# A change to a kernel

A Trainium2 kernel in raw Bass. Each change is traced through the code before it is run; then its result is given, and at the end why.

## The inputs

From the reference program:

~~~python
kernel_name = 'mk_early_fusion_d1_tok_img512_r4_1567cb'
~~~

The reference program's inputs, by name, type and shape:

~~~text
x: float32 [64, 3, 224, 224]
txt: float32 [64, 32, 128]
L0_tok_conv_w: float32 [768, 128]
L0_tok_conv_b: float32 [128]
L0_tok_cls_token: float32 [1, 1, 128]
L0_tok_pos_embed: float32 [1, 197, 128]
L0_tok_ln1_w: float32 [4, 128]
L0_tok_ln1_b: float32 [4, 128]
L0_tok_qkv_w: float32 [4, 128, 384]
L0_tok_qkv_b: float32 [4, 384]
L0_tok_proj_w: float32 [4, 128, 128]
L0_tok_proj_b: float32 [4, 128]
L0_tok_ln2_w: float32 [4, 128]
L0_tok_ln2_b: float32 [4, 128]
L0_tok_fc1_w: float32 [4, 128, 256]
L0_tok_fc1_b: float32 [4, 256]
L0_tok_fc2_w: float32 [4, 256, 128]
L0_tok_fc2_b: float32 [4, 128]
L0_tok_norm_w: float32 [128]
L0_tok_norm_b: float32 [128]
L0_attn_conv_w: float32 [128, 1, 4]
L0_attn_conv_b: float32 [128]
L0_attn_q_w: float32 [128, 128]
L0_attn_mem_w1: float32 [128, 128]
L0_attn_mem_w2: float32 [128, 128]
L0_attn_eta_w1: float32 [128, 128]
L0_attn_eta_w2: float32 [128, 128]
L0_attn_alpha_w1: float32 [128, 128]
L0_attn_alpha_w2: float32 [128, 128]
L0_ffn_gate_w: float32 [128, 16]
L0_ffn_w1: float32 [16, 128, 512]
L0_ffn_b1: float32 [16, 512]
L0_ffn_w2: float32 [16, 512, 128]
L0_ffn_b2: float32 [16, 128]
L0_ffn_sw1: float32 [128, 512]
L0_ffn_sb1: float32 [512]
L0_ffn_sw2: float32 [512, 128]
L0_ffn_sb2: float32 [128]
~~~

## The kernel

This version passes the check below. Parts that the changes do not touch are left out, as marked.

~~~python
from contextlib import ExitStack
import concourse.bass as bass
from concourse import mybir
F32 = mybir.dt.float32
BF16 = mybir.dt.bfloat16
I32 = mybir.dt.int32
U32 = mybir.dt.uint32
ALU = mybir.AluOpType
ACT = mybir.ActivationFunctionType
AX = mybir.AxisListType
B, D, HEADS, HD = 64, 128, 8, 16
DEPTH, HID = 4, 256
NTOK = 197
TC = 99
TB = 2 * TC
PAIRS = B // 2
PW = 2 * TB
KC = 3 * 16 * 16 // 128
TXT = 32
L = NTOK + TXT
T = B * L
EPS = 1e-5
# ... lines 23 to 25 left out
def wait(eng, sem, value):
    if isinstance(value, int) and value <= 0:
        return
    eng.wait_ge(sem, value)
# ... lines 30 to 55 left out
class Sems:
    def __init__(self, nc, ctx, names):
        self.nc, self.all = nc, {}
        for n in names.split():
            self.all[n] = ctx.enter_context(nc.semaphore(n))
    def __getitem__(self, name):
        return self.all[name]
    def clear(self):
        nums = sorted(s.num for s in self.all.values())
        first = nums[0]
        for a, b in zip(nums, nums[1:] + [None]):
            if b != a + 1:
                self.nc.gpsimd.sem_clear(range(first, a + 1))
                first = b
        self.nc.all_engine_barrier()
# ... lines 71 to 88 left out
TURNED_PART, MAXED_PART = 1, 2
NORM_AT = (1, 6, 11, 16, 21, 26)
NORMED = len(NORM_AT)
def layers_phase(nc, g, A):
    with ExitStack() as ctx:
# ... lines 94 to 100 left out
        def sb(name, shape, dt=F32):
            return ctx.enter_context(nc.sbuf_tensor("a_" + name, shape, dt))
# ... lines 103 to 106 left out
        stats, mv, ve, rstd = sb("stats", [TC, 4, 6]), sb("mv", [TC, 4, 2]), sb("ve", [TC, 4]), sb("rstd", [TC, 4])
# ... lines 108 to 117 left out
        ident = sb("ident", [TC, TC], BF16)
        rec = sb("rec", [TC, 16])
        shared = sb("shared", [128, 3 * 2 * KC * TB + KC * D + 4 * D + 2 * PW])
        def places(shapes, at=0):
# ... lines 122 to 140 left out
        e_ve, e_rstd, e_shift = (sb(f"e_{n}", [TC, 4, 1]) for n in ("ve", "rstd", "shift"))
        S = ctx.enter_context(nc.psum_tensor("a_S", [128, 2, 512], F32))
        St = ctx.enter_context(nc.psum_tensor("a_St", [128, 2, 512], F32))
        O, M0, M1, M2 = (ctx.enter_context(nc.psum_tensor(n, [128, 512], F32)) for n in ("a_O", "a_M0", "a_M1", "a_M2"))
# ... lines 145 to 209 left out
        with nc.Block() as block:
# ... lines 211 to 567 left out
            def _(pool):
# ... lines 569 to 638 left out
                def norm(n, part):
# ... lines 640 to 647 left out
                    if part == 5:
                        wait(pool, s["e_xw"], n + 1)
                        rows = g.h[0:TC, 4 * n:4 * n + 4, :]
# ... lines 651 to 654 left out
            def _(dve):
# ... lines 656 to 704 left out
                def attn(l, i, p, even, live, y):
                    nxt, then, last = live(1), live(2), live(-1)
                    def bn(t0):
# ... lines 708 to 795 left out
                def norm(n, part):
# ... lines 797 to 813 left out
                    if part == 5:
                        wait(dve, s["e_xn"], n + 1)
                        wait(dve, s["e_norm"], 16)
                        rows = g.h[0:TC, 4 * n:4 * n + 4, :]
# ... lines 818 to 821 left out
def vit(nc, g, A, ctx):
    g.ident = ctx.enter_context(nc.sbuf_tensor("ident", [128, 128], F32))
    g.neg_half = ctx.enter_context(nc.sbuf_tensor("neg_half", [128, 1], F32))
    g.eps = ctx.enter_context(nc.sbuf_tensor("eps", [128, 1], F32))
    g.h = ctx.enter_context(nc.sbuf_tensor("h", [128, 2 * B, D], F32))
    g.all_mean = ctx.enter_context(nc.sbuf_tensor("all_mean", [128, 128], F32))
# ... lines 828 to 830 left out
def lay_out(np, x, p):
    f = {k: np.asarray(v) for k, v in p.items()}
    xp = np.asarray(x).reshape(B, 3, 14, 16, 14, 16).transpose(0, 1, 3, 5, 2, 4).reshape(B, KC, 128, 196)
    X = np.zeros((B, 128, KC, TB), np.float32)
# ... lines 835 to 839 left out
    rows = np.concatenate([f["cls_token"].reshape(1, D), np.repeat(f["conv_b"][None], NTOK - 1, 0)])
# ... lines 841 to 843 left out
    return {
# ... lines 845 to 850 left out
        "norm": np.repeat(np.stack([f["norm_w"], f["norm_b"]])[None], TC, 0),
        "ident": np.eye(128, dtype=np.float32),
    }
TL = 115
WL = 2 * L
# ... lines 856 to 874 stand in the diff
        gel, arg = ([[sb(f"{n}{p}{k}", [D, WL]) for k in range(2)] for p in range(2)] for n in ("gel", "arg"))
        Tp, Cp = (ctx.enter_context(nc.psum_tensor(n, [128, 512], F32)) for n in ("f_T", "f_C"))
        Up, Zp = ([ctx.enter_context(nc.psum_tensor(f"f_{n}{k}", [128, 512], F32)) for k in range(2)] for n in "UZ")
        txt_in, sent = ([s[f"f_{n}{p}"] for p in range(4)] for n in ("txt", "out"))
        rows = [TC, TC - 1, TC, TC - 1, 2 * TXT]
        def live(n):
            return 0 <= n < PAIRS
        def normed(n, t):
            return g.h[0:TC, 4 * n + t, :] if n < NORMED and t < 4 else y[n % 4][:, t, :]
        def xc(n):
            return g.xT[:, n * WL:(n + 1) * WL]
        with nc.Block() as block:
            @block.sync
            def _(sp):
                for dst, src, sem in ((taps, "taps", "f_taps"), (gate_w, "gate_w", "f_gate_w")):
# ... lines 890 to 893 left out
                for i in range(-LAST, PAIRS):
# ... lines 895 to 900 left out
                    if live(n):
                        wait(sp, s["f_y"], n + 1 - NORMED)
                        for t in range(4):
                            row = n * WL + (t // 2) * L + (t % 2) * TC
                            sp.dma_start(g.hcat[row:row + rows[t], :],
                                         normed(n, t)[0:rows[t]]).then_inc(sent[n % 4], 16)
                for p in range(4):
                    sp.wait_ge(sent[p], 16 * PAIRS)
                sp.wait_ge(s["f_txt"], 16)
            @block.tensor
            def _(pe):
                def down(n):
                    for k in range(2):
                        wait(pe, s["f_gelu"], 2 * n + k + 1)
                        wait(pe, s["f_arg"], 2 * n - 1 + k)
                        nc.tensor.matmul(Zp[k][:, 0:WL], gate_w[:, 2 * k + 1, :], gel[n % 2][k][:],
# ... lines 917 to 947 stand in the diff
                        down(i - 2)
                    if live(i + 1):
                        conv(i + 1)
# ... lines 951 to 955 left out
            def _(act):
                def gelu(n):
                    for k in range(2):
                        wait(act, s["f_up"], 2 * n + k + 1)
                        wait(act, s["f_down"], 2 * n - 3 + k)
                        nc.scalar.activation(gel[n % 2][k][:], Up[k][:, 0:WL], ACT.Gelu).then_inc(s["f_gelu"], 1)
                def normalise(n):
                    wait(act, s["f_shift"], n + 1 - NORMED)
                    wait(act, s["f_z"], n - 3)
                    wait(act, sent[n % 4], 64 * (n // 4))
                    for t in range(4):
# ... lines 967 to 1001 stand in the diff
                    for k in range(2):
                        wait(pool, s["f_tanh"], 2 * n + k + 1)
                        wait(pool, s["f_sum"], 2 * n - 1 + k)
# ... lines 1005 to 1019 stand in the diff
                                            norm[:, 1, :].unsqueeze(1).to_broadcast([TC, 4, D]),
# ... lines 1021 to 1058 stand in the diff
                    wait(dve, s["f_y"], n + 1 - NORMED)
                    wait(dve, txt_in[n % 4], 16 * (n // 4 + 1))
                    wait(dve, s["f_aggr2"], n)
                    for t in range(5):
                        bn = nc.vector.bn_stats(stats2[:, t, :], normed(n, t))
# ... lines 1064 to 1095 stand in the diff
                    nc.vector.tensor_tensor(arg[n % 2][k][:], Zp[k][:, 0:WL], xc(n), ALU.add).then_inc(s["f_arg"], 1)
                for p in range(4):
                    nc.vector.memset(y[p][:, 4, :], 0.0).then_inc(s["f_set"], 1)
                for p in range(2):
# ... lines 1100 to 1131 stand in the diff
        s = Sems(nc, ctx, "g_sum g_set g_mean g_scan g_pair")
        def sb(name, shape, dt=F32):
            return ctx.enter_context(nc.sbuf_tensor("g_" + name, shape, dt))
        mean, zero, one_step = sb("mean", [128, 2, L]), sb("zero", [128, L]), sb("one", [128, 2, L])
# ... lines 1136 to 1169 left out
def memory_phase(nc, g, A):
    with ExitStack() as ctx:
        s = Sems(nc, ctx, "y_load y_set y_xc y_q y_sq y_max y_rinv y_qn y_qT y_q2 y_up y_gelu y_g2 y_down y_hc0 y_hc1 "
                 "y_pre y_h2 y_stats y_aggr y_ve y_rstd y_zn y_zout0 y_zout1 y_turned y_zs y_zst y_logit y_lg")
        def sb(name, shape, dt=F32):
            return ctx.enter_context(nc.sbuf_tensor("y_" + name, shape, dt))
        w = sb("w", [D, 3, D])
        router = sb("router", [D, 16])
        xc = [sb(f"xc{p}", [D, WL + 1]) for p in range(2)]
        junk, ss, rinv = sb("junk", [TL, 4, D]), sb("ss", [TL, 4]), sb("rinv", [TL, 4])
# ... lines 1180 to 1185 left out
        stats, mv, ve, rstd = sb("stats", [TL, 4, 6]), sb("mv", [TL, 4, 2]), sb("ve", [TL, 4]), sb("rstd", [TL, 4])
# ... lines 1187 to 1193 left out
        rows = [TL, TL - 1, TL, TL - 1]
        cols = [(t // 2) * L + (t % 2) * TL for t in range(4)]
        with nc.Block() as block:
# ... lines 1197 to 1320 left out
            def _(dve):
# ... lines 1322 to 1326 left out
                def body(i, p, live):
# ... lines 1328 to 1334 left out
                    if live(1):
# ... lines 1336 to 1341 left out
                        for t in range(4):
                            bn = nc.vector.bn_stats(stats[:, t, :], g.h[0:TL, bass.ds((i + 1) * 4 + t, 1), :]
# ... lines 1344 to 1347 left out
                        for t in range(4):
                            bn = nc.vector.bn_aggr(mv[:, t, :], stats[:, t, :])
# ... lines 1350 to 1375 left out
                run_pairs(dve, body, 3)
        s.clear()
E = 16
CAP = T // E
# ... lines 1380 to 1386 stand in the diff
GROUPS = [[0], [1], [2, 3], [4, 5, 6, 7], [8, 9, 10, 11, 12, 13, 14, 15]]
XROWS, XCOLS = [120, 112, 112, 114], [0, 120, 232, 344]
XL = 120
SLOTS = WL + XCOLS[3] + XL
# ... lines 1391 to 1401 stand in the diff
                 "bounds hot found local inside placed token turned copied y done0 done1 "
                 + " ".join(f"x{e}{m}" for e in range(E) for m in range(2)))
        W = T // 8
        def sb(name, shape, dt=F32):
            return ctx.enter_context(nc.sbuf_tensor("z_" + name, shape, dt))
        sw1, sw2, sb1 = sb("sw1", [D, EH]), sb("sw2", [128, 4, D]), sb("sb1", [128, 4])
        sb2 = sb("sb2", [TL, D])
# ... lines 1409 to 1414 left out
        run64 = prob_run[0:B, :].bitcast(BF16).rearrange("p (e n) -> p e n", n=RUN)
        runx = sb("runx", [128, 8, RUN], BF16)
        wide = sb("wide", [128, 2 * W])
        gt, tie = wide[:, 0:W], wide[:, W:2 * W]
        first, last = sb("first", [B, E]), sb("last", [B, E])
        by_eighth = wide[0:TL, 0:2 * B * E].rearrange("p (c q k e) -> p c q k e", c=2, q=8, k=8)
        run = sb("run", [128, W])
# ... lines 1422 to 1428 stand in the diff
        old = g.h[:].rearrange("p t d -> p (t d)")
        def reuse(pair, pairs, parts=128):
            return old[0:parts, pair * 512:(pair + pairs) * 512]
        tokens_of = [old] * 9 + [g.xT[:]] * (E - 9)
        x = [tokens_of[e][0:XL, (e % 9) * 8 * ROW:(e % 9 + 1) * 8 * ROW].rearrange("p (k n) -> p k n", n=ROW)
             for e in range(E)]
        ew1 = [reuse(21 + p, 1) for p in range(2)]
# ... lines 1436 to 1438 left out
        eb2 = g.xT[0:XL, 18 * WL:18 * WL + E * D].rearrange("p (e d) -> p e d", d=D)
        U = [ctx.enter_context(nc.psum_tensor(f"z_U{n}", [128, 512], F32)) for n in range(4)]
        O = [ctx.enter_context(nc.psum_tensor(f"z_O{p}", [128, 512], F32)) for p in range(2)]
        X, C = (ctx.enter_context(nc.psum_tensor(n, [128, 512], F32)) for n in ("z_X", "z_C"))
        fail = X[:, 0:1].bitcast(I32)
        summed, sent = [s["sum0"], s["sum1"]], [s["sent0"], s["sent1"]]
        ew, done = [s["ew0"], s["ew1"]], [s["done0"], s["done1"]]
# ... lines 1446 to 1456 left out
        def expert_of(n):
            return n - FIRST_EXPERT if 0 <= n - FIRST_EXPERT < E else None
        with nc.Block() as block:
            @block.sync
# ... lines 1461 to 1467 stand in the diff
                for c in range(2):
                    n = TL - c
                    sp.dma_start(g.table[:, D:ROW].rearrange("(b l) e -> l b e", l=L)[c * TL:c * TL + n],
                                 g.logits[0:n, c]).then_inc(s["table"], 16)
                sp.wait_ge(s["t_final"], 3)
                def write(n):
                    for e in GROUPS[n]:
                        sp.dma_start(g.counts[e].rearrange("(k b) n -> k (b n)", k=8),
                                     runx[e::E].rearrange("p b n -> p (b n)")).then_inc(save[n], 16)
# ... lines 1477 to 1499 left out
            def _(pe):
                def up(n, parts=range(4)):
                    u = n - PAIRS
                    if u >= 0:
                        wait(pe, ew[u // 2 % 2], 32 * (u // 4 + 1))
                        wait(pe, s["copied"], u + 1)
                    for k in parts:
                        wait(pe, s["gelu"], 4 * (n - 1) + k + 1)
                        if u < 0:
                            w, m = sw1, g.xT[:, n * WL:(n + 1) * WL]
                        else:
                            w, m = ew1[u // 2 % 2], eT[u % 2][:, 0:WL]
                        nc.tensor.matmul(U[k][:, 0:WL], w[:, k * 128:(k + 1) * 128], m, start=True,
                                         stop=True).then_inc(s["up"], 1)
                def down(n, tiles=range(4)):
                    u = n - PAIRS
                    w = sw2 if u < 0 else ew2[u // 2 % 2]
                    rows, cols = (TL, COLS) if u < 0 else (XL, XCOLS)
                    wait(pe, summed[n % 2], n // 2)
                    wait(pe, s["gelu"], 4 * (n + 1))
                    for t in tiles:
                        to = O[n % 2][0:rows, t * D:(t + 1) * D]
# ... lines 1522 to 1535 left out
                def turn_prob(k):
                    wait(pe, s["r_prob"], 2)
                    for q in (2 * k, 2 * k + 1):
                        for c in range(2):
                            n, at = TL - c, q % 2 * L + c * TL
                            mm = nc.tensor.transpose((X, C, O[0], O[1])[k][:, at:at + n],
                                                     by_eighth[0:n, c, q].rearrange("p k e -> p (k e)"),
                                                     g.ident[0:n, 0:n])
                    mm.then_inc(s["r_turn"], 1)
                def count(k):
                    wait(pe, s["t_count"], k + 1)
                    wait(pe, s["t_step"], k)
# ... lines 1548 to 1567 stand in the diff
                up(0)
                turned = found = 0
                for n in range(PAIRS + UNITS):
# ... lines 1571 to 1579 left out
                    if len(bits) == 2:
                        up(n + 1, range(2))
                        count(bits[0])
                        up(n + 1, range(2, 4))
                        down(n, range(1))
                        count(bits[1])
# ... lines 1586 to 1600 stand in the diff
                    down(n, range(2))
                    if n == LAST_BIT + 1:
                        pe.wait_ge(s["t_step"], BITS)
                        pe.wait_ge(s["t_pref"], 1)
                        nc.tensor.matmul(C[:, 0:1], same[:], n_gt[:], start=True, stop=False)
                        nc.tensor.matmul(C[:, 0:1], ahead[:], run[:, W - 1:W], start=False, stop=True).then_inc(s["t_off"], 1)
                    if n == LAST_BIT + 2:
# ... lines 1608 to 1617 stand in the diff
                    u = n - PAIRS
                    for k in range(4):
                        wait(act, s["up"], 4 * n + k + 1)
                        wait(act, s["down"], n - 1)
                        bias = sb1[:, k:k + 1] if u < 0 else eb1[:, u // 2, k:k + 1]
                        nc.scalar.activation(gel[n % 2][:, k, 0:WL], U[k][:, 0:WL], ACT.Gelu_apprx_tanh,
                                             bias=bias).then_inc(s["gelu"], 1)
                def copy_x(u):
                    wait(act, s["turned"], u + 1)
                    wait(act, s["up"], 4 * (PAIRS + u - 1))
# ... lines 1628 to 1630 left out
                def send(n):
                    p = n % 2
                    act.wait_ge(summed[p], n // 2 + 1)
                    rows = out[n * WL:(n + 1) * WL, :].rearrange("(b l) d -> l b d", b=2)
# ... lines 1635 to 1652 left out
            def _(pool):
                def gather(e, rounds=range(4)):
                    if e < 9:
                        wait_summed(pool, ((e + 1) * 8 * ROW - 1) // 512)
                    else:
                        wait(pool, s["up"], 4 * (((e - 8) * 8 * ROW - 1) // WL + 1))
                    for r in rounds:
                        wait(pool, s["token"], 4 * e + r + 1)
                        for t in range(2):
                            k = 2 * r + t
                            n = XL
                            nc.gpsimd.indirect_dma_start(
                                out=x[e][0:n, k, :], out_offset=None, in_=g.table[:, :],
                                in_offset=bass.IndirectOffsetOnAxis(g.token[0:n, e, k:k + 1].bitcast(U32), 0))\
                                .then_inc(x_in[e][r // 2], 16)
# ... lines 1668 to 1684 left out
                pool.wait_ge(s["load"], 112)
                for n in range(PAIRS):
                    wait_summed(pool, n // 2 - 1)
                    h2 = g.h[0:TL, 4 * n:4 * n + 4, :]
                    nc.gpsimd.tensor_tensor(h2, h2, sb2[:].unsqueeze(1).to_broadcast([TL, 4, D]),
                                            ALU.add).then_inc(s["bias"], 1)
                pool.wait_ge(s["table"], 32)
                for e in range(AHEAD):
                    gather(e)
                for p in range(2):
# ... lines 1695 to 1702 stand in the diff
            def _(dve):
                def total_of(n):
                    u = n - PAIRS
                    p = n % 2
                    wait(dve, s["down"], n + 1)
                    if u < 0:
                        wait(dve, sent[p], 32 * (n // 2))
                        wait(dve, s["bias"], n + 1)
                        nc.vector.tensor_tensor(ys[p][:], O[p][0:TL, :].rearrange("p (t d) -> p t d", t=4),
                                                g.h[0:TL, 4 * n:4 * n + 4, :], ALU.add).then_inc(summed[p], 1)
# ... lines 1713 to 1773 left out
                    nc.vector.tensor_copy(runx[:, :, BLK], before[:]).then_inc(s["t_final"], 1)
                    dve.wait_ge(s["t_final"], 2)
                    nc.vector.tensor_tensor(runx[:, :, BLK + 2], before[:], runx[:, :, BLK], ALU.subtract).then_inc(s["t_final"], 1)
                def one_hot(e):
                    n = group[e]
                    es = GROUPS[n]
                    if e == es[0]:
                        dve.wait_ge(back[n], 16 * len(es))
                        at = slice(es[0], es[-1] + 1)
                        nc.vector.tensor_tensor(first[:, at], run64[:, at, BLK], run64[:, at, BLK + 2],
                                                ALU.add).then_inc(s["bounds"], 1)
                        dve.wait_ge(s["bounds"], 2 * n + 1)
                        nc.vector.tensor_tensor(last[:, at], first[:, at], run64[:, at, BLK - 1],
                                                ALU.add).then_inc(s["bounds"], 1)
                        dve.wait_ge(s["bounds"], 2 * n + 2)
                    nc.vector.tensor_scalar(hot[e % 2], order[:], first[:, e:e + 1], None,
                                            ALU.is_ge).then_inc(s["hot"], 1)
                    dve.wait_ge(s["hot"], 2 * e + 1)
# ... lines 1792 to 1811 stand in the diff
                nc.vector.memset(zero[:], 0.0).then_inc(s["t_set"], 1)
                def wide_b(a):
                    return a.unsqueeze(2).to_broadcast([TL, B, E])
                for c in range(2):
                    lg = g.logits[:, c]
                    nc.vector.tensor_reduce(mx[:, c, :], lg, AX.X, ALU.max).then_inc(s["r_max"], 1)
                    dve.wait_ge(s["r_max"], c + 1)
                    nc.vector.tensor_tensor(lg, lg, wide_b(mx[:, c, :]), ALU.subtract).then_inc(s["r_sub"], 1)
# ... lines 1820 to 1837 left out
                for n in range(PAIRS + UNITS):
                    bits, e = bits_of(n), expert_of(n)
                    for k in bits:
                        settle(k)
                        if k + 1 < BITS:
                            search(k + 1)
                        else:
# ... lines 1845 to 1864 stand in the diff
def constants(np):
    p = np.arange(128)
    same = (p[:, None] % E == p[None, :] % E).astype(np.float32)
    first = np.array([m * WL + c for m in range(2) for c in XCOLS])
    return {
# ... lines 1870 to 1876 stand in the diff
    return {
        "txt": np.asarray(txt).reshape(B * TXT, D),
        "taps": np.ascontiguousarray(np.concatenate([a["conv_w"][:, 0, :], a["conv_b"][:, None]], 1)),
        "gate_w": np.ascontiguousarray(np.stack([a["eta_w1"], a["eta_w2"], a["alpha_w1"], a["alpha_w2"]], 1)),
# ... lines 1881 to 1888 left out
def build(nc, A, out):
    with ExitStack() as ctx:
        g = Core()
        vit(nc, g, A, ctx)
        g.xT = ctx.enter_context(nc.sbuf_tensor("xT", [D, T], F32))
        g.logits = ctx.enter_context(nc.sbuf_tensor("logits", [TL, 2, B, E], F32))
        g.token = ctx.enter_context(nc.sbuf_tensor("token", [XL, E, 8], I32))
# ... lines 1896 to 1907 left out
def kernel(x, txt, **params):
# ... lines 1909 to 1911 left out
    def part(prefix):
# ... lines 1913 to 1916 left out
    A = {k: nc.dram_tensor(f"in_{k}", v.shape, mybir.dt.from_np(v.dtype), kind="ExternalInput").ap()
# ... lines 1918 to 1922 left out
~~~

## The check

Each version is built for the chip and then run in the instruction-level simulator with its race detector on. The run must end, and the outputs must be finite and agree with the reference within bounds. A version can fail by a data race, a semaphore race, a deadlock, NaN or inf, wrong values, a read of memory that it has not written, or a refusal by the build. The simulator fills memory that was never written with NaN and refuses most reads of bytes that still belong to an earlier tile.

## Change 1, to the kernel above

~~~diff
--- before.py
+++ after.py
@@ -856,19 +856,18 @@
 def fuse_phase(nc, g, A):
     LAST = 7
     with ExitStack() as ctx:
-        s = Sems(nc, ctx, "f_taps f_gate_w f_txt f_set f_diag f_centred "
+        s = Sems(nc, ctx, "f_taps f_gate_w f_txt f_set f_diag "
                  + " ".join(f"f_txt{p} f_out{p}" for p in range(4)) +
-                 " f_stats f_aggr f_ve f_rstd f_shift f_xn f_xw f_y f_stats2 f_aggr2 f_ve2 f_rstd2 "
-                 "f_z f_turned f_zT f_conv f_xc f_up f_gelu f_down f_arg f_tanh f_sum")
+                 " f_stats f_aggr f_ve f_rstd f_shift f_xn f_xw f_y f_stats2 f_aggr2 f_ve2 f_rstd2 f_shift2 "
+                 "f_z f_turned f_zT f_first f_conv f_xc f_up f_gelu f_down f_arg f_tanh f_sum")
         def sb(name, shape, dt=F32):
             return ctx.enter_context(nc.sbuf_tensor("f_" + name, shape, dt))
         taps, gate_w, norm = sb("taps", [D, 5]), sb("gate_w", [D, 4, D]), g.norm
-        centre, tap_diag, diag = sb("centre", [D, D]), sb("tap_diag", [D, 4, D]), sb("diag", [D, 4, D])
+        diag = sb("diag", [D, 3, D])
         stats, stats2 = sb("stats", [TC, 4, 6]), sb("stats2", [TC, 5, 6])
-        mv, ve, rstd, shift = ([sb(f"{n}{p}", [TC, 4, w]) for p in range(2)]
-                               for n, w in (("mv", 2), ("ve", 1), ("rstd", 1), ("shift", 1)))
-        mv2, ve2 = sb("mv2", [TC, 5, 2]), sb("ve2", [TC, 5, 1])
-        rstd2 = [sb(f"rstd2{p}", [TC, 5, 1]) for p in range(2)]
+        mv, mv2 = sb("mv", [TC, 4, 2]), sb("mv2", [TC, 5, 2])
+        ve, nm, rstd, shift = ([sb(f"{n}{p}", [TC, 4, 1]) for p in range(2)] for n in ("ve", "nm", "rstd", "shift"))
+        ve2, nm2, rstd2, shift2 = ([sb(f"{n}2{p}", [TC, 5, 1]) for p in range(2)] for n in ("ve", "nm", "rstd", "shift"))
         y = [sb(f"y{p}", [TC, 5, D]) for p in range(4)]
         z = [sb(f"z{p}", [TC, 5, D]) for p in range(2)]
         zT = [sb(f"zT{p}", [D, 2, L + 3]) for p in range(2)]
@@ -917,31 +916,29 @@
                                          start=True, stop=True).then_inc(s["f_down"], 1)
                 def conv(n):
                     if n == 0:
-                        pe.wait_ge(s["f_diag"], 6)
+                        pe.wait_ge(s["f_diag"], 3)
                     wait(pe, s["f_zT"], n + 1)
                     wait(pe, s["f_xc"], n)
-                    for k in range(4):
+                    for k in range(3):
                         mm = nc.tensor.matmul(Cp[:, 0:WL].rearrange("p (b l) -> p b l", b=2), diag[:, k, :],
-                                              zT[n % 2][:, :, k:k + L], start=(k == 0), stop=(k == 3))
+                                              zT[n % 2][:, :, k:k + L], start=(k == 0), stop=(k == 2))
                     mm.then_inc(s["f_conv"], 1)
                 def turn(n):
                     wait(pe, s["f_z"], n + 1)
                     wait(pe, s["f_zT"], n)
+                    wait(pe, s["f_first"], n)
                     for t in range(4):
-                        at = (t // 2) * NTOK + (t % 2) * TC
+                        at = (t // 2) * L + (t % 2) * TC
                         nc.tensor.transpose(Tp[:, at:at + rows[t]], z[n % 2][0:rows[t], t, :],
                                             g.ident[0:rows[t], 0:rows[t]])
-                    nc.tensor.transpose(Tp[:, 2 * NTOK:WL], z[n % 2][0:rows[4], 4, :],
-                                        g.ident[0:rows[4], 0:rows[4]]).then_inc(s["f_turned"], 1)
+                    nc.tensor.transpose(Tp[:, 0:WL].rearrange("p (b l) -> p b l", b=2)[:, :, NTOK:], z[n % 2][0:rows[4], 4, :],
+                                        g.ident[0:rows[4], 0:rows[4]].rearrange("p (b l) -> p b l", b=2))                        .then_inc(s["f_turned"], 1)
                 def up(n):
                     wait(pe, s["f_xc"], n + 1)
                     for k in range(2):
                         wait(pe, s["f_gelu"], 2 * n - 1 + k)
                         nc.tensor.matmul(Up[k][:, 0:WL], gate_w[:, 2 * k, :], xc(n),
                                          start=True, stop=True).then_inc(s["f_up"], 1)
-                pe.wait_ge(s["f_diag"], 5)
-                nc.tensor.matmul(Cp[:], centre[:], tap_diag[:].rearrange("p k d -> p (k d)"),
-                                 start=True, stop=True).then_inc(s["f_centred"], 1)
                 pe.wait_ge(s["f_gate_w"], 16)
                 for i in range(-LAST, PAIRS + 3):
                     if live(i - 2):
@@ -967,35 +964,35 @@
                         a = nc.scalar.activation(y[n % 4][:, t, :], g.h[0:TC, 4 * n + t, :], ACT.Identity,
                                                  bias=shift[n % 2][:, t, :], scale=rstd[n % 2][:, t, :])
                     a.then_inc(s["f_xn"], 1)
-                def conv_out(n):
-                    wait(act, s["f_conv"], n + 1)
-                    nc.scalar.activation(xc(n), Cp[:, 0:WL], ACT.Identity, bias=taps[:, 4:5]).then_inc(s["f_xc"], 1)
+                def normalise_again(n):
+                    wait(act, s["f_shift2"], n + 1)
+                    wait(act, s["f_turned"], n - 1)
+                    for t in range(5):
+                        a = nc.scalar.activation(z[n % 2][:, t, :], normed(n, t), ACT.Identity,
+                                                 bias=shift2[n % 2][:, t, :], scale=rstd2[n % 2][:, t, :])
+                    a.then_inc(s["f_z"], 1)
                 def turned_out(n):
                     wait(act, s["f_turned"], n + 1)
                     wait(act, s["f_conv"], n - 1)
-                    nc.scalar.activation(zT[n % 2][:, :, 3:3 + NTOK],
-                                         Tp[:, 0:2 * NTOK].rearrange("p (b l) -> p b l", b=2), ACT.Copy)
-                    nc.scalar.activation(zT[n % 2][:, :, 3 + NTOK:],
-                                         Tp[:, 2 * NTOK:WL].rearrange("p (b l) -> p b l", b=2),
+                    nc.scalar.activation(zT[n % 2][:, :, 3:], Tp[:, 0:WL].rearrange("p (b l) -> p b l", b=2),
                                          ACT.Copy).then_inc(s["f_zT"], 1)
                 def tanh(n):
                     for k in range(2):
                         wait(act, s["f_arg"], 2 * n + k + 1)
                         nc.scalar.activation(arg[n % 2][k][:], arg[n % 2][k][:], ACT.Tanh,
                                              scale=0.5).then_inc(s["f_tanh"], 1)
-                act.wait_ge(s["f_taps"], 16)
                 act.wait_ge(s["f_set"], 1 + 4 + 2)
                 for i in range(-LAST, PAIRS + 3):
                     if live(i - 1):
                         gelu(i - 1)
                     if NORMED <= i + 6 < PAIRS:
                         normalise(i + 6)
-                    if live(i + 1):
-                        conv_out(i + 1)
+                    if live(i - 2):
+                        tanh(i - 2)
+                    if live(i + 3):
+                        normalise_again(i + 3)
                     if live(i + 2):
                         turned_out(i + 2)
-                    if live(i - 2):
-                        tanh(i - 2)
             @block.gpsimd
             def _(pool):
                 def sums(n):
@@ -1005,15 +1002,14 @@
                         nc.gpsimd.tensor_tensor(g.gate_sum[:, k, :], g.gate_sum[:, k, :], arg[n % 2][k][:],
                                                 ALU.add).then_inc(s["f_sum"], 1)
                 def second_rstd(n):
-                    wait(pool, s["f_aggr2"], n + 1)
-                    wait(pool, s["f_rstd2"], n)
-                    nc.gpsimd.tensor_tensor(ve2[:, :, 0], mv2[:, :, 1], g.eps[0:TC, 0:1].to_broadcast([TC, 5]),
-                                            ALU.add).then_inc(s["f_ve2"], 1)
-                    wait(pool, s["f_ve2"], n + 1)
+                    wait(pool, s["f_ve2"], 2 * (n + 1))
                     wait(pool, s["f_z"], n - 1)
-                    nc.gpsimd.tensor_tensor(rstd2[n % 2][:, :, 0], ve2[:, :, 0],
+                    nc.gpsimd.tensor_tensor(rstd2[n % 2][:, :, 0], ve2[n % 2][:, :, 0],
                                             g.neg_half[0:TC, 0:1].to_broadcast([TC, 5]),
                                             ALU.pow).then_inc(s["f_rstd2"], 1)
+                    wait(pool, s["f_rstd2"], n + 1)
+                    nc.gpsimd.tensor_tensor(shift2[n % 2][:, :, 0], nm2[n % 2][:, :, 0], rstd2[n % 2][:, :, 0],
+                                            ALU.mult).then_inc(s["f_shift2"], 1)
                 def bias(n):
                     wait(pool, s["f_xw"], n + 1 - NORMED)
                     nc.gpsimd.tensor_tensor(y[n % 4][:, 0:4, :], y[n % 4][:, 0:4, :],
@@ -1021,38 +1017,37 @@
                                             ALU.add).then_inc(s["f_y"], 1)
                 def first_rstd(n):
                     p = n % 2
-                    wait(pool, s["f_aggr"], n + 1 - NORMED)
-                    wait(pool, s["f_rstd"], n - 1 - NORMED)
-                    nc.gpsimd.tensor_tensor(ve[p][:, :, 0], mv[p][:, :, 1], g.eps[0:TC, 0:1].to_broadcast([TC, 4]),
-                                            ALU.add).then_inc(s["f_ve"], 1)
-                    wait(pool, s["f_ve"], n + 1 - NORMED)
+                    wait(pool, s["f_ve"], 2 * (n + 1 - NORMED))
                     wait(pool, s["f_xn"], n - 1 - NORMED)
                     nc.gpsimd.tensor_tensor(rstd[p][:, :, 0], ve[p][:, :, 0],
                                             g.neg_half[0:TC, 0:1].to_broadcast([TC, 4]),
                                             ALU.pow).then_inc(s["f_rstd"], 1)
+                    wait(pool, s["f_rstd"], n + 1 - NORMED)
+                    nc.gpsimd.tensor_tensor(shift[p][:, :, 0], nm[p][:, :, 0], rstd[p][:, :, 0],
+                                            ALU.mult).then_inc(s["f_shift"], 1)
                 nc.gpsimd.memset(g.gate_sum[:], 0.0).then_inc(s["f_set"], 1)
                 pool.wait_ge(s["f_set"], 1 + 4 + 2)
                 for i in range(-LAST, PAIRS + 4):
+                    if NORMED <= i + 6 < PAIRS:
+                        first_rstd(i + 6)
                     if live(i - 3):
                         sums(i - 3)
                     if live(i + 4):
                         second_rstd(i + 4)
                     if NORMED <= i + 5 < PAIRS:
                         bias(i + 5)
-                    if NORMED <= i + 7 < PAIRS:
-                        first_rstd(i + 7)
             @block.vector
             def _(dve):
-                def scale(n):
-                    wait(dve, s["f_rstd2"], n + 1)
-                    wait(dve, s["f_turned"], n - 1)
-                    done = 4 if n < NORMED else 0
-                    if done:
-                        nc.vector.tensor_tensor(z[n % 2][:, 0:4, :], g.h[0:TC, 4 * n:4 * n + 4, :],
-                                                rstd2[n % 2][:, 0:4, :].to_broadcast([TC, 4, D]), ALU.mult)
-                    nc.vector.tensor_tensor(z[n % 2][:, done:5, :], y[n % 4][:, done:5, :],
-                                            rstd2[n % 2][:, done:5, :].to_broadcast([TC, 5 - done, D]),
-                                            ALU.mult).then_inc(s["f_z"], 1)
+                def first_part(n):
+                    if n == 0:
+                        dve.wait_ge(s["f_taps"], 16)
+                    wait(dve, s["f_zT"], n + 1)
+                    nc.vector.tensor_scalar(xc(n), Tp[:, 0:WL], taps[:, 3:4], taps[:, 4:5], ALU.mult,
+                                            ALU.add).then_inc(s["f_first"], 1)
+                def conv_sum(n):
+                    wait(dve, s["f_conv"], n + 1)
+                    wait(dve, s["f_first"], n + 1)
+                    nc.vector.tensor_tensor(xc(n), Cp[:, 0:WL], xc(n), ALU.add).then_inc(s["f_xc"], 1)
                 def second_stats(n):
                     if n == 0:
                         dve.wait_ge(s["f_set"], 1 + 4 + 2)
@@ -1064,32 +1059,35 @@
                     bn.then_inc(s["f_stats2"], 1)
                 def second_aggr(n):
                     wait(dve, s["f_stats2"], n + 1)
-                    wait(dve, s["f_ve2"], n)
+                    wait(dve, s["f_ve2"], 2 * n)
                     for t in range(5):
                         bn = nc.vector.bn_aggr(mv2[:, t, :], stats2[:, t, :])
                     bn.then_inc(s["f_aggr2"], 1)
+                    wait(dve, s["f_aggr2"], n + 1)
+                    wait(dve, s["f_shift2"], n - 1)
+                    nc.vector.tensor_scalar(ve2[n % 2][:, :, 0], mv2[:, :, 1], EPS, None, ALU.add).then_inc(s["f_ve2"], 1)
+                    nc.vector.tensor_scalar(nm2[n % 2][:, :, 0], mv2[:, :, 0], -1.0, None, ALU.mult).then_inc(s["f_ve2"], 1)
                 def weight(n):
                     wait(dve, s["f_xn"], n + 1 - NORMED)
                     nc.vector.tensor_tensor(y[n % 4][:, 0:4, :], y[n % 4][:, 0:4, :],
                                             norm[:, 0, :].unsqueeze(1).to_broadcast([TC, 4, D]),
                                             ALU.mult).then_inc(s["f_xw"], 1)
-                def first_shift(n):
-                    p = n % 2
-                    wait(dve, s["f_rstd"], n + 1 - NORMED)
-                    wait(dve, s["f_xn"], n - 1 - NORMED)
-                    nc.vector.scalar_tensor_tensor(shift[p][:, :, 0], mv[p][:, :, 0], -1.0, rstd[p][:, :, 0],
-                                                   ALU.mult, ALU.mult).then_inc(s["f_shift"], 1)
                 def first_stats(n):
                     wait(dve, s["f_aggr"], n - NORMED)
                     for t in range(4):
                         bn = nc.vector.bn_stats(stats[:, t, :], g.h[0:TC, 4 * n + t, :])
                     bn.then_inc(s["f_stats"], 1)
                 def first_aggr(n):
-                    wait(dve, s["f_stats"], n + 1 - NORMED)
-                    wait(dve, s["f_shift"], n - 1 - NORMED)
+                    p, m = n % 2, n - NORMED
+                    wait(dve, s["f_stats"], m + 1)
+                    wait(dve, s["f_ve"], 2 * m)
                     for t in range(4):
-                        bn = nc.vector.bn_aggr(mv[n % 2][:, t, :], stats[:, t, :])
+                        bn = nc.vector.bn_aggr(mv[:, t, :], stats[:, t, :])
                     bn.then_inc(s["f_aggr"], 1)
+                    wait(dve, s["f_aggr"], m + 1)
+                    wait(dve, s["f_shift"], m - 1)
+                    nc.vector.tensor_scalar(ve[p][:, :, 0], mv[:, :, 1], EPS, None, ALU.add).then_inc(s["f_ve"], 1)
+                    nc.vector.tensor_scalar(nm[p][:, :, 0], mv[:, :, 0], -1.0, None, ALU.mult).then_inc(s["f_ve"], 1)
                 def argument(n, k):
                     wait(dve, s["f_down"], 2 * n + k + 1)
                     wait(dve, s["f_sum"], 2 * n - 3 + k)
@@ -1100,32 +1098,25 @@
                     nc.vector.memset(zT[p][:, :, 0:3], 0.0).then_inc(s["f_set"], 1)
                 for i in range(-LAST, PAIRS + 3):
                     if i == 4 - LAST:
-                        nc.vector.tensor_tensor(centre[:], g.ident[:], g.all_mean[:], ALU.subtract).then_inc(s["f_diag"], 1)
                         dve.wait_ge(s["f_taps"], 16)
-                        for k in range(4):
-                            nc.vector.tensor_scalar(tap_diag[:, k, :], g.ident[:], taps[:, k:k + 1], None,
+                        for k in range(3):
+                            nc.vector.tensor_scalar(diag[:, k, :], g.ident[:], taps[:, k:k + 1], None,
                                                     ALU.mult).then_inc(s["f_diag"], 1)
-                    if i == 5 - LAST:
-                        dve.wait_ge(s["f_centred"], 1)
-                        nc.vector.tensor_copy(diag[:].rearrange("p k d -> p (k d)"), Cp[:]).then_inc(s["f_diag"], 1)
-                    if live(i + 3):
-                        scale(i + 3)
+                    if live(i + 1):
+                        first_part(i + 1)
                     if live(i + 4):
                         second_stats(i + 4)
-                    if NORMED <= i + 6 < PAIRS:
-                        first_shift(i + 6)
+                        second_aggr(i + 4)
+                    if live(i - 2):
+                        argument(i - 2, 0)
+                        argument(i - 2, 1)
+                    if NORMED <= i + 5 < PAIRS:
+                        weight(i + 5)
                     if NORMED <= i + 7 < PAIRS:
                         first_stats(i + 7)
-                    if live(i + 4):
-                        second_aggr(i + 4)
-                    if NORMED <= i + 5 < PAIRS:
-                        weight(i + 5)
-                    if live(i - 2):
-                        argument(i - 2, 0)
-                    if NORMED <= i + 7 < PAIRS:
                         first_aggr(i + 7)
-                    if live(i - 2):
-                        argument(i - 2, 1)
+                    if live(i + 1):
+                        conv_sum(i + 1)
         s.clear()
 def gate_phase(nc, g):
     with ExitStack() as ctx:
@@ -1380,7 +1371,7 @@
 EH = 512
 BLK = L
 ROW = D + E
-RUN = BLK + 4
+RUN = BLK + 3
 ROWS = [TL, TL - 1, TL, TL - 1]
 COLS = [(t // 2) * L + (t % 2) * TL for t in range(4)]
 BITS = 30
@@ -1391,11 +1382,11 @@
 FIRST_BIT = 1
 LAST_BIT = FIRST_BIT + 2 * (BITS // 5) - 1
 FIRST_EXPERT = LAST_BIT + 4
-AHEAD = 12
+AHEAD = 13
 def tail_phase(nc, g, A, out):
     UNITS = 2 * E
     with ExitStack() as ctx:
-        s = Sems(nc, ctx, "load_w load ew0 ew1 gel_pad eb2 bias b_part up gelu down sum0 sum1 sent0 sent1 "
+        s = Sems(nc, ctx, "load_w load ew0 ew1 gel_pad eb2 bias up gelu down sum0 sum1 sent0 sent1 "
                  "r_max r_sub r_exp r_sum r_inv r_prob r_turn r_copy scored table "
                  "t_set t_cand t_pre t_count t_total t_step t_gt t_tie t_pref t_off t_need t_sel t_run t_runoff "
                  "t_first t_rel t_start t_final save0 save1 save2 save3 save4 back0 back1 back2 back3 back4 "
@@ -1422,7 +1413,7 @@
         same, ahead = sb("same", [128, 128]), sb("ahead", [128, 128])
         cand, pre = (sb(n, [128, 1], I32) for n in ("cand", "pre"))
         cnt, n_gt, need, zero = sb("cnt", [128, 1]), sb("n_gt", [128, 1]), sb("need", [128, 1]), sb("zero", [128, 1])
-        before, base = sb("before", [128, 8]), sb("base", [128, 8])
+        before, block_no = sb("before", [128, 8]), sb("block_no", [128, 8])
         slot, order = sb("slot", [XL, 8]), sb("order", [B, SLOTS])
         hot = [gt[0:B, p * SLOTS // 2:(p + 1) * SLOTS // 2].bitcast(BF16) for p in range(2)]
         local, inside, junk = sb("local", [XL, 4]), sb("inside", [XL, 4]), sb("junk", [XL, 4, BLK])
@@ -1461,7 +1452,7 @@
             def _(sp):
                 for dst, src in ((sw1, "sw1"), (sb1, "sb1"), (sw2, "sw2")):
                     sp.dma_start(dst[:], A[src]).then_inc(s["load_w"], 16)
-                for dst, src in ((same, "same_expert"), (sb2, "sb2"), (ahead, "ahead"), (base, "base"), (slot, "slot"),
+                for dst, src in ((same, "same_expert"), (sb2, "sb2"), (ahead, "ahead"), (block_no, "block_no"), (slot, "slot"),
                                  (order, "order"), (eb1, "eb1")):
                     sp.dma_start(dst[:], A[src]).then_inc(s["load"], 16)
                 sp.wait_ge(s["scored"], 2)
@@ -1548,20 +1539,16 @@
                     wait(pe, s["r_copy"], 4)
                     nc.tensor.matmul(C[:, 0:1], same[:], cnt[:], start=True, stop=True).then_inc(s["t_total"], 1)
                 def find(e, r, turned):
+                    n_r = 4 * e + r
                     if r == 0:
                         wait(pe, s["t_start"], 1)
                         wait(pe, s["hot"], 2 * (e + 1))
-                    wait(pe, s["token"], 4 * e + 2 * r)
+                    wait(pe, s["token"], n_r - 1)
                     wait(pe, s["copied"], turned)
-                    for k in range(4):
-                        at = r * WL + XCOLS[k]
-                        bank, to = (C, X)[k // 2], k % 2 * 256
-                        one = hot[e % 2][:, at:at + XL]
-                        nc.tensor.matmul(bank[0:XL, to:to + BLK], one, run64[:, e, 0:BLK], start=True, stop=True)
-                        for part in range(2):
-                            mm = nc.tensor.matmul(bank[0:XL, to + BLK:to + BLK + 2], one,
-                                                  run64[:, e, BLK + 2 * part:BLK + 2 * part + 2],
-                                                  start=(part == 0), stop=(part == 1))
+                    for t in range(2):
+                        at = r // 2 * WL + XCOLS[r % 2 * 2 + t]
+                        mm = nc.tensor.matmul((C, X)[r % 2][0:XL, t * 256:t * 256 + RUN], hot[e % 2][:, at:at + XL],
+                                              run64[:, e, :], start=True, stop=True)
                     mm.then_inc(s["found"], 1)
                 pe.wait_ge(s["load_w"], 48)
                 pe.wait_ge(s["gel_pad"], 2)
@@ -1586,15 +1573,20 @@
                         down(n, range(1, 4))
                         continue
                     if n + 1 < PAIRS + UNITS:
-                        up(n + 1)
+                        up(n + 1, range(2))
+                    if e is not None:
+                        find(e, 0, turned)
+                        found += 1
+                    if n + 1 < PAIRS + UNITS:
+                        up(n + 1, range(2, 4))
                     if n == 0:
                         for k in range(4):
                             turn_prob(k)
                         pe.wait_ge(s["r_copy"], 4)
                         pe.wait_ge(s["load"], 112)
                     if e is not None:
-                        find(e, 0, turned)
-                        found += 2
+                        find(e, 1, turned)
+                        found += 1
                     if PAIRS <= n + 2 < PAIRS + UNITS:
                         turn_x(n + 2 - PAIRS, found)
                         turned += 1
@@ -1608,10 +1600,13 @@
                         pe.wait_ge(s["t_run"], 1)
                         pe.wait_ge(s["t_need"], 1)
                         nc.tensor.matmul(C[:, 0:1], ahead[:], run[:, W - 1:W], start=True, stop=True).then_inc(s["t_runoff"], 1)
+                    if e is not None:
+                        find(e, 2, turned)
+                        found += 1
                     down(n, range(2, 4))
                     if e is not None:
-                        find(e, 1, turned)
-                        found += 2
+                        find(e, 3, turned)
+                        found += 1
             @block.scalar
             def _(act):
                 def gelu(n):
@@ -1695,8 +1690,8 @@
                     pool.wait_ge(sent[p], 16 * PAIRS)
                 for e in range(E):
                     scatter(e)
-                    if AHEAD + e // 2 < E:
-                        gather(AHEAD + e // 2, (0, 1) if e % 2 == 0 else (2, 3))
+                    if AHEAD + e // 4 < E:
+                        gather(AHEAD + e // 4, (e % 4,))
                 for p in range(2):
                     pool.wait_ge(done[p], 128 * (E // 2))
             @block.vector
@@ -1792,20 +1787,22 @@
                     nc.vector.scalar_tensor_tensor(out=hot[e % 2], in0=order[:], scalar=last[:, e:e + 1],
                                                    in1=hot[e % 2], op0=ALU.is_lt, op1=ALU.mult).then_inc(s["hot"], 1)
                 def tokens(e, r):
-                    n_r = 2 * e + r
-                    two = [bank[:].rearrange("p (t n) -> p t n", n=256) for bank in (C, X)]
+                    n_r, p = 4 * e + r, r % 2
+                    bank = (C, X)[p][0:XL, :].rearrange("p (t n) -> p t n", n=256)
+                    at = local[:, 2 * p:2 * p + 2]
                     dve.wait_ge(s["found"], n_r + 1)
-                    for k in range(2):
-                        nc.vector.tensor_tensor(local[:, 2 * k:2 * k + 2], slot[:, 4 * r + 2 * k:4 * r + 2 * k + 2],
-                                                two[k][0:XL, :, BLK], ALU.subtract).then_inc(s["local"], 1)
-                    for k in range(4):
-                        dve.wait_ge(s["local"], 2 * n_r + 1 + k // 2)
-                        nc.vector.tensor_scalar(junk[:, k, :], two[k // 2][0:XL, k % 2, 0:BLK], local[:, k:k + 1], None,
+                    nc.vector.tensor_tensor(at, slot[:, 2 * r:2 * r + 2], bank[:, :, BLK],
+                                            ALU.subtract).then_inc(s["local"], 1)
+                    dve.wait_ge(s["local"], 2 * n_r + 1)
+                    nc.vector.tensor_tensor(at, at, bank[:, :, BLK + 2], ALU.subtract).then_inc(s["local"], 1)
+                    dve.wait_ge(s["local"], 2 * n_r + 2)
+                    for t in range(2):
+                        k = 2 * p + t
+                        nc.vector.tensor_scalar(junk[:, k, :], bank[:, t, 0:BLK], local[:, k:k + 1], None,
                                                 ALU.is_le, ALU.add, accum_out=inside[:, k:k + 1]).then_inc(s["inside"], 1)
-                    for k in range(2):
-                        dve.wait_ge(s["inside"], 4 * n_r + 2 * k + 2)
-                        nc.vector.tensor_tensor(g.token[:, e, 4 * r + 2 * k:4 * r + 2 * k + 2], two[k][0:XL, :, BLK + 1],
-                                                inside[:, 2 * k:2 * k + 2], ALU.add).then_inc(s["token"], 1)
+                    dve.wait_ge(s["inside"], 2 * n_r + 2)
+                    nc.vector.scalar_tensor_tensor(g.token[:, e, 2 * r:2 * r + 2], bank[:, :, BLK + 1], float(BLK),
+                                                   inside[:, 2 * p:2 * p + 2], ALU.mult, ALU.add).then_inc(s["token"], 1)
                 for p in range(2):
                     nc.vector.memset(gel[p][:, :, WL:], 0.0).then_inc(s["gel_pad"], 1)
                 nc.vector.memset(cand[:], 1 << (BITS - 1)).then_inc(s["t_cand"], 1)
@@ -1845,20 +1842,19 @@
                             chosen()
                     if n == FIRST_BIT - 1:
                         dve.wait_ge(s["load"], 112)
-                        nc.vector.tensor_copy(runx[:, :, BLK + 1], base[:]).then_inc(s["b_part"], 1)
-                        dve.wait_ge(s["b_part"], 1)
-                        nc.vector.tensor_tensor(runx[:, :, BLK + 3], base[:], runx[:, :, BLK + 1],
-                                                ALU.subtract).then_inc(s["t_final"], 1)
+                        nc.vector.tensor_copy(runx[:, :, BLK + 1], block_no[:]).then_inc(s["t_final"], 1)
                     if n == LAST_BIT + 1:
                         ranked()
                         placed()
                     if e is not None:
                         tokens(e, 0)
+                        tokens(e, 1)
                         if e + 1 < E:
                             one_hot(e + 1)
+                        tokens(e, 2)
                     total_of(n)
                     if e is not None:
-                        tokens(e, 1)
+                        tokens(e, 3)
                     if expert_of(n + 1) == 0:
                         one_hot(0)
         s.clear()
@@ -1870,7 +1866,7 @@
         "same_expert": same, "ahead": same * (p[:, None] // E < p[None, :] // E).astype(np.float32),
         "slot": (first[None, :] + np.arange(XL)[:, None]).astype(np.float32),
         "order": np.repeat(np.arange(SLOTS, dtype=np.float32)[None], B, 0),
-        "base": ((p[:, None] // E * 8 + np.arange(8)[None, :]) * BLK).astype(np.float32),
+        "block_no": (p[:, None] // E * 8 + np.arange(8)[None, :]).astype(np.float32),
     }
 def lay_out_rest(np, txt, attn, ffn):
     a, f = ({k: np.asarray(v) for k, v in d.items()} for d in (attn, ffn))
~~~

### Trace

1. Hunks in order.
- Fuse setup: semaphore `f_centred` goes, `f_shift2` and `f_first` come; `centre` and `tap_diag` go, `diag` shrinks to three taps, `mv` becomes single, `ve`, `nm`, `rstd`, `shift` and their second set become pairs.
- PE: `conv` runs three taps, `turn` writes Tp in `(b l)` order and waits on `f_first`, the centring matmul goes.
- ACT: `normalise_again` replaces `conv_out`, `turned_out` is one copy, the loop is reordered.
- Pool: `second_rstd` and `first_rstd` also make the shifts.
- DVE: `first_part` and `conv_sum` are new; the aggr functions make `ve` and `nm`.
- Tail: RUN falls to BLK+3, AHEAD rises to 13, `base` becomes `block_no`, `find` and `tokens` run four rounds instead of two, gather pacing and PE/DVE order change.

2. Does `turn` fill every column of Tp? With L=229 and WL=458, t=0 covers 0..98, t=1 covers 99..196, t=2 covers 229..327, t=3 covers 328..425. The text transpose writes `[:, :, NTOK:]`, that is 197..228 and 426..457. All 458 are written. The identity `[64, 64]` viewed as `[64, 2, 32]` has the same 64 columns, text rows 0..31 go to b=0, and fp32 avoids the narrow-transpose pairing described in the Trainium skill's PSUM page. A shape check on a 3-D output inside the builder is not visible; this remains a small risk.

3. Is the convolution the same function? zT columns 0..2 are zero and data starts at 3, so tap 3 sees exactly Tp. `first_part` computes Tp*taps[3]+taps[4] into xc(n); `conv_sum` adds the three-tap Cp. Centring formerly sat in diag; now `normalise_again` uses bias `-mean*rstd`. Equal mathematically.

4. Tp is now read by two engines. Can they collide in a bank? `turned_out(n)` on ACT increments `f_zT`; `first_part(n)` waits `f_zT` n+1, so it starts after ACT's read. `turn(n)` waits `f_zT` n and `f_first` n, so PE writes after both reads of n-1. For n=1 that is 1 and 1. Closed. Cp: `conv(n)` waits `f_xc` n, now raised by `conv_sum(n-1)`, and `conv_sum` waits `f_conv` n+1. `conv_sum` also waits `f_first` n+1 before reading xc on the same engine.

5. Second statistics, n=5: `second_aggr` waits `f_ve2` 10, so both reads of mv2 for n=4 are finished; waits `f_aggr2` 6 for its own output; waits `f_shift2` 4, so Pool has finished with ve2[1] and nm2[1] of n=3. Pool waits `f_ve2` 12 and `f_z` 4, so ACT has left rstd2[1] and shift2[1] of n=3. It then waits `f_rstd2` 6 before the product. ACT waits `f_shift2` 6, and z[1] is protected by `f_turned` 4. Every pair is ordered.

6. First statistics, n=8, m=2: DVE waits `f_ve` 4 and `f_shift` 1; Pool waits `f_ve` 6, `f_xn` 1, then `f_rstd` 3; ACT waits `f_shift` 3. At m=0 and 1 the waits fall to zero or below where no predecessor exists. y[n%4] in `normalise(n)` waits `f_z` n-3; at trip i that is z(i+2), issued by ACT in trip i-1, so no self-wait in the future.

7. Does the new order deadlock? In trip i, DVE `first_part(i+1)` needs `turned_out(i+1)`, ACT trip i-1. `second_stats(i+4)` needs bias(i+4), Pool trip i-1. Arguments need PE `down(i-2)`, first in PE trip i. ACT `tanh(i-2)` needs those arguments; `normalise_again(i+3)` needs Pool trip i-1. `conv_sum(i+1)` needs PE `conv(i+1)`, which needs `f_zT` i+2 and `conv_sum(i)`, both from trip i-1. The `up` and `turn` calls are left out; after conv, `turn(i+2)` needs `first_part(i+1)` of trip i and `turn(i+3)` needs `first_part(i+2)` of trip i+1, whose DVE predecessors need only work issued earlier on PE. Either place is acyclic. First trips: diag is written at i=-3, conv(0) runs at i=-1 and waits for exactly 3 increments. Last trips reach `down(31)` at i=33, and Pool reaches `sums(31)` at i=34.

8. Removed waits: ACT's `f_taps` wait goes with ACT's use of taps; `first_part(0)` has its own. `f_centred` has no remaining printed user. ACT reads y text rows: `f_shift2` follows DVE, which waited `txt_in` and `f_y`.

9. Tail values: RUN=232, columns 229 high part of before, 230 block number, 231 low part. Block numbers reach 63, exact in BF16, and counts reach 229, also exact. The token is block_no*229+inside, as before. `one_hot` still reads BLK, BLK+2 and BLK-1. `t_final` reaches 3: block copy, before copy, subtraction. The loads still number 7, so 112 holds. The size of prob_run and the counts shape are left out.

10. `find`: each output is 232 fp32 columns at 0 or 256, inside one bank. The last start is 458+344=802, end 922=SLOTS. Both matmuls use `start=True` on disjoint columns and neither accumulates later, so cleared bits do no harm. Round n_r waits token n_r-1, which is the token of n_r-2 in the same bank. DVE waits found n_r+1; local reaches 2n_r+1 then 2n_r+2; inside reaches 2n_r+2; token rises once. Token totals stay at 4 per expert, matching `gather`.

11. hot[(e+1)%2] is rewritten after tokens(e,1), and tokens(e-1,3) had already waited for the last reader of that buffer. `found` passed to `turn_x` is 4e+2, the same value as before. `find(e,2)` now stands before `down(n, range(2, 4))` and waits copied≥turned. `copy_x` needs `turned` and `up` only up to tile n. ACT's loop order is left out: an ACT send(n) ahead of that copy would close a cycle, but the printed lines do not show one. DVE needs found(e,2) before `total_of(n)`, and PE issues it before finishing down, so no cycle there.

12. `gather`: experts 0..12 run ahead, then e=0..3 give 13, 4..7 give 14, 8..11 give 15, each with rounds 0..3. x slots are distinct: nine slots of 1152 end at 10368, below 21*512=10752; g.xT slots end at 8064, below 18*458=8244. Expert 12 waits up 4*(4607//458+1)=44, covering its columns. Expert 15's last round follows scatter(11), which needs nothing of expert 15.

13. Weighing: no fault was found. The riskiest new access is DVE's read of Tp beside ACT and PE, closed by `wait(dve, s["f_zT"], n + 1)` and `wait(pe, s["f_first"], n)`. The residual risks are the 3-D transpose output at the build and the unseen ACT order in the tail. The forecast is a pass.

Verdict before the run: it passes the check (chance of passing: 81 in 100).

### Result

The version passed the check. It also gave the right result on a Trainium2 chip.

## Why change 1 passed

A near version failed with a data race:

~~~text
PsumBankConflict: PSUM bank conflict (core 0): PE WRITE(f_T) and the earlier PE WRITE(f_T) both use PSUM bank 0, partitions 0-31, and nothing orders them: the earlier instruction is PE instruction #17893 and engine PE is only synchronized with PE instructions through #17888. PSUM collision: two Tensor Engine matmuls from different row tiles (stationary operands at SBUF partitions 0 and 32, tiling mode 32x128) write the same PSUM bank quadrant (partitions 0-127 and 0-127) without ordering. The PE array runs different row tiles of one tiling mode concurrently; on trn2 this is NRT error 1004 (PSUM_COLLISION) at 4 or more fp32 columns per matmul and silently wrong sums at 1-2 columns.
[cut]
~~~

From that version to this one:

~~~diff
--- before.py
+++ after.py
@@ -932,8 +932,6 @@
                         nc.tensor.transpose(Tp[:, at:at + rows[t]], z[n % 2][0:rows[t], t, :],
                                             g.ident[0:rows[t], 0:rows[t]])
-                    for b in range(2):
-                        of = slice(b * TXT, (b + 1) * TXT)
-                        mm = nc.tensor.transpose(Tp[:, b * L + NTOK:(b + 1) * L], z[n % 2][of, 4, :], g.ident[of, of])
-                    mm.then_inc(s["f_turned"], 1)
+                    nc.tensor.transpose(Tp[:, 0:WL].rearrange("p (b l) -> p b l", b=2)[:, :, NTOK:], z[n % 2][0:rows[4], 4, :],
+                                        g.ident[0:rows[4], 0:rows[4]].rearrange("p (b l) -> p b l", b=2))                        .then_inc(s["f_turned"], 1)
                 def up(n):
                     wait(pe, s["f_xc"], n + 1)
~~~

The easiest place to break was the text transpose in `turn`. Text columns had to move from one run after both images to the end of each `L`-column half of Tp. The near version did this with two transposes per pair, reading `z[n % 2][of, 4, :]` with `of` = 0..31 and then 32..63. Their stationary operands start at partitions 0 and 32, two row tiles of one 32x128 mode. Both write bank `f_T`, and no wait stands between them. The message names exactly this: two PE writes to f_T from partitions 0 and 32. The rule is in the message and in the Trainium skill's PSUM page: different row tiles of one tiling mode may not write the same quadrant of one bank at the same time, and queue order does not prevent it.

This version issues one transpose of `z[n % 2][0:rows[4], 4, :]`, 64 rows from partition 0. The split moves into the output pattern `[:, :, NTOK:]`, columns 197..228 and 426..457. The other four transposes read 99 or 98 rows, also from partition 0. No second row tile exists. Reads of Tp before reuse are closed by `wait(pe, s["f_zT"], n)` and `wait(pe, s["f_first"], n)`.

The trace in hindsight. The forecast was right. Step 2 came nearest: it showed that one 64-row transpose fills both text runs, but checked only coverage, view and dtype. Step 4 treated Tp's bank as a matter between engines. Neither asked whether transposes writing Tp start at different SBUF partitions, which is the risk the near version met; all five start at partition 0. Step 13 therefore ranked the DVE read of Tp highest and missed this one. Step 1 is loose where it says that `ve`, `rstd`, `shift` and the second set become pairs: `ve`, `rstd`, `shift` and `rstd2` were pairs already, and only `nm`, `ve2`, `nm2` and `shift2` are new as pairs. Recounted and holding: 458 columns, 922 = SLOTS, RUN 232, 112 for seven loads, up 44 for expert 12. The result settles the doubt on the 3-D transpose output, and that of step 11 on the ACT order. Steps 7, 9 and 11 left calls, shapes or order to left-out lines.

To carry over. When a change splits or regroups transposes or matmuls that write the same quadrant of one PSUM bank, list the SBUF start partition and row count of each stationary operand: two row tiles of one tiling mode need ordering between them, while one instruction with a split output pattern needs none.
